# A change to a kernel

A Trainium2 kernel in Tile for eight cores. Each change is traced through the code before it is run; then its result is given, and at the end why.

## The inputs

From the reference program:

~~~python
kernel_name = 'mk_xattn_ffn_d1_seqx_r4_a539ad'
_drawn_inputs = setup_float32
def setup_float32(seed: int=0):
    np.random.seed(seed)
    _w = jnp.asarray
    def _rec_inputs():
        import jax
        import jax.numpy as jnp
        _rk = jax.random.key(0)
        x = 0.0003765 + 1 * jax.random.normal(jax.random.fold_in(_rk, 1), (8, 256, 512), jnp.float32)
        _lenS = 256 - jax.random.randint(jax.random.fold_in(_rk, 7), (8,), 0, max(1, 256 // 4) + 1, jnp.int32)
        _lenS2 = 256 - jax.random.randint(jax.random.fold_in(_rk, 8), (8,), 0, max(1, 256 // 4) + 1, jnp.int32)
        _ctx_2048P = jax.random.normal(jax.random.fold_in(_rk, 11), (8, 16, 512), jnp.float32)
        _ctx_2048c = jax.random.dirichlet(jax.random.fold_in(_rk, 511), 0.3 * jnp.ones((16,), jnp.float32), (8, 256))
        _ctx_2048t = jnp.einsum('bsk,bkd->bsd', _ctx_2048c, _ctx_2048P)
        _ctx_2048t = _ctx_2048t * jax.lax.rsqrt(jnp.mean(jnp.square(_ctx_2048t)) + 1e-12) * 0.953939
        ctx_2048 = -0.000292821 + 1.00034 * (_ctx_2048t + 0.3 * jax.random.normal(jax.random.fold_in(_rk, 611), (8, 256, 512), jnp.float32))
        return (x, ctx_2048)
    x, ctx_2048 = _rec_inputs()
    def _L0_xattn_setup():
        import jax, jax.numpy as jnp
        import numpy as np
        key = jax.random.key(0)
        k1, k2, k3, k4, k5 = jax.random.split(key, 5)
        B, D_MODEL, L = (2, 256, 512)
        HEAD_DIM = 8
        H = D_MODEL // HEAD_DIM
        return {'k': jax.random.normal(k1, (B, D_MODEL, L), dtype=jnp.float32), 'v': jax.random.normal(k2, (B, D_MODEL, L), dtype=jnp.float32), 'q': jax.random.normal(k3, (B, D_MODEL, L), dtype=jnp.float32), 'ssm_kernel': jax.random.normal(k4, (H, L), dtype=jnp.float32), 'D': jax.random.normal(k5, (H,), dtype=jnp.float32), 'head_dim': HEAD_DIM}
    _L0_xattn_all = _L0_xattn_setup()
    _L0_xattn_in = {k: v for k, v in _L0_xattn_all.items() if k in ('ssm_kernel', 'D')}
    del _L0_xattn_all
    def _L0_ffn_setup():
        import jax, jax.numpy as jnp
        import numpy as np
        HIDDEN = 512
        INTER = 2048
        BATCH, LOCAL_SEQ = (2, 1024)
        key = jax.random.key(0)
        k1, k2, k3 = jax.random.split(key, 3)
        h_shard = jax.random.normal(k1, (BATCH, LOCAL_SEQ, HIDDEN), dtype=jnp.float32)
        w_gate_up = jax.random.normal(k2, (2 * INTER, HIDDEN), dtype=jnp.float32) * 0.02
        w_down = jax.random.normal(k3, (HIDDEN, INTER), dtype=jnp.float32) * 0.02
        return {'h_shard': h_shard, 'w_gate_up': w_gate_up, 'w_down': w_down}
    _L0_ffn_all = _L0_ffn_setup()
    _L0_ffn_in = {k: v for k, v in _L0_ffn_all.items() if k in ('w_gate_up', 'w_down')}
    del _L0_ffn_all
    return {'x': x, 'ctx_2048': ctx_2048, 'L0_xattn_ssm_kernel': _L0_xattn_in['ssm_kernel'], 'L0_xattn_D': _L0_xattn_in['D'], 'L0_ffn_w_gate_up': _L0_ffn_in['w_gate_up'], 'L0_ffn_w_down': _L0_ffn_in['w_down']}
def setup_float32(seed=0):
    import zlib
    import numpy as np
    out = dict(_drawn_inputs(seed))
    spreads = {}
    factors = {'L0_ffn_w_gate_up': 8.0, 'L0_ffn_w_down': 8.0}
    for name, (base, spread) in spreads.items():
        noise = np.random.default_rng([zlib.crc32(name.encode()), seed]).standard_normal(out[name].shape)
        drawn = base * np.exp(spread * noise) if base else spread * noise
        out[name] = jnp.asarray(drawn.astype(out[name].dtype))
    for name, factor in factors.items():
        out[name] = (out[name] * factor).astype(out[name].dtype)
    return out
def setup_inputs():
    return {k: jnp.asarray(v).astype(jnp.bfloat16) for k, v in setup_float32(0).items()}
~~~

## The kernel

This version passes the check below.

~~~python
import concourse.bass as bass
from concourse import mybir
from concourse.masks import make_identity
BF16 = mybir.dt.bfloat16
F32 = mybir.dt.float32
ALU = mybir.AluOpType
ACTF = mybir.ActivationFunctionType
EPS = 1e-5
GROUPS = [list(range(8))]
def input_shard_spec():
    ax = ("core_a", "core_b", "hbm")
    return {
        "x": (None, ax, None),
        "ctx_2048": (None, ax, None),
        "L0_xattn_ssm_kernel": (ax, None),
        "L0_xattn_D": (ax,),
        "L0_ffn_w_gate_up": (ax, None),
        "L0_ffn_w_down": (None, ax),
    }
def raw(ap, offset, dims):
    return bass.AP(tensor=ap.tensor, offset=ap.offset + offset, ap=[list(ap.ap[0])] + dims)
def kernel(tc, ins, outs):
    nc = tc.nc
    out = outs[0]
    x = ins["x"][:, :, :].rearrange("(t b) q l -> t q b l", t=2)
    ctx = ins["ctx_2048"][:, :, :].rearrange("(t b) q l -> t q b l", t=2)
    sk, dd = ins["L0_xattn_ssm_kernel"], ins["L0_xattn_D"]
    wgu = ins["L0_ffn_w_gate_up"][:, :].rearrange("(c p) h -> c p h", p=128)
    wd = ins["L0_ffn_w_down"][:, :].rearrange("(c p) i -> p c i", p=128)
    E = mybir.EngineType
    with tc.manual_schedule(engines={E.PE, E.Activation, E.DVE, E.Pool, E.SP}), tc.sbuf_pool(name="sbuf", bufs=1) as sb, tc.psum_pool(name="psum", bufs=1) as ps, \
            tc.tile_pool(name="dram", bufs=1, space=bass.MemoryType.DRAM) as dr:
        def tile(name, shape, dt=BF16, **kw):
            return sb.tile(shape, dt, name=name, **kw)
        def bank(name, shape, dt, tag, bufs):
            return ps.tile(shape, dt, name=name, tag=tag, bufs=bufs)
        ident = tile("ident", [128, 128])
        ctx_sb = [tile(f"ctx{t}", [128, 512]) for t in range(2)]
        x_sb = [tile(f"x{t}", [128, 512]) for t in range(2)]
        wg_sb = [tile(f"wg{c}", [128, 512]) for c in range(4)]
        wd_sb = tile("wd_sb", [128, 4, 256])
        d_bc = tile("d_bc", [128, 4])
        zero = tile("zero", [128, 512])
        pad = dr.tile([4, 256], BF16, name="pad")
        toepA = tile("toepA", [128, 4, 384])
        toep0 = tile("toep0", [128, 4, 128])
        mhalf = tile("mhalf", [128, 1], F32)
        scr = tile("scr", [128, 1])
        z4 = tile("z4", [4, 128])
        nc.gpsimd.memset(z4[:], 0.0)
        nc.vector.memset(zero[:], 0.0)
        ska, pa = sk[:], pad[:]
        nc.sync.dma_start(out=ctx_sb[0][:], in_=ctx[0])
        nc.sync.dma_start(out=pad[:, 128:256], in_=sk[:, 0:128])
        nc.sync.dma_start(out=x_sb[0][:], in_=x[0])
        nc.sync.dma_start(out=wg_sb[0][:], in_=wgu[0])
        nc.sync.dma_start(out=toepA[:], in_=bass.AP(tensor=ska.tensor, offset=ska.offset + 1,
                                                    ap=[[1, 128], [512, 4], [1, 384]]))
        nc.gpsimd.dma_start(out=pad[:, 0:128], in_=z4[:])
        make_identity(nc, ident[:])
        nc.gpsimd.dma_start(out=d_bc[:], in_=bass.AP(tensor=dd[:].tensor, offset=dd[:].offset, ap=[[0, 128], [1, 4]]))
        nc.gpsimd.memset(mhalf[:], -0.5)
        nc.scalar.activation(scr[:], zero[:, 0:1], ACTF.Silu)
        nc.scalar.dma_start(out=toep0[:], in_=bass.AP(tensor=pa.tensor, offset=pa.offset + 1,
                                                      ap=[[1, 128], [256, 4], [1, 128]]))
        nc.sync.dma_start(out=wg_sb[1][:], in_=wgu[1])
        nc.sync.dma_start(out=ctx_sb[1][:], in_=ctx[1])
        for c in range(2, 4):
            nc.sync.dma_start(out=wg_sb[c][:], in_=wgu[c])
        nc.sync.dma_start(out=x_sb[1][:], in_=x[1])
        nc.sync.dma_start(out=wd_sb[:], in_=wd)
        wp = bank("wp", [128, 512], F32, "yp", 3)
        def warm(n, cols=512):
            for _ in range(n):
                nc.tensor.matmul(wp[:, 0:cols], zero[:, 0:128], zero[:, 0:cols], start=True, stop=True)
        wgT = [tile(f"wgT{c}", [128, 4, 128]) for c in range(4)]
        wdT = tile("wdT", [128, 2, 512])
        wgA = [tile(f"wgA{c}", [128, 8, 512]) for c in range(4)]
        wdA = tile("wdA", [128, 8, 1024])
        cols = [(0, 0, 512), (1, 0, 256), (1, 256, 256)]
        every = [tile(f"every{k}", [128, 8, n]) for k, (_, _, n) in enumerate(cols)]
        fin = [tile(f"fin{k}", [128, n]) for k, (_, _, n) in enumerate(cols)]
        k2 = [tile(f"k2_{t}", [128, 16, 64]) for t in range(2)]
        q2 = [tile(f"q2_{t}", [128, 16, 64]) for t in range(2)]
        kv = [tile(f"kv_{t}", [128, 16, 144]) for t in range(2)]
        x2 = [tile(f"x2_{t}", [128, 512], F32) for t in range(2)]
        xnT = [tile(f"xnT_{t}", [128, 4, 128]) for t in range(2)]
        hT = [tile(f"hT_{t}", [128, 16, 128]) for t in range(2)]
        with tc.collective(replica_groups=GROUPS, sems=8,
                           shared_outs=[a[:] for a in wgA] + [wdA[:]] + [e[:] for e in every]) as cc:
            def broadcast(k, dst, src):
                inc = cc.remote_dma_broadcast_einops(dst, src, remote_sem=cc.sems[k], repeat="R p f -> S p R f")
                cc.wait_inc(cc.sems[k], inc, acquire=[dst])
            def transpose4(src):
                pt = bank("pt", [128, 4, 128], BF16, "mix", 3)
                for b in range(4):
                    nc.tensor.transpose(pt[:, b, :], src(b), ident[:])
                return pt
            def rstd(stats, tag):
                mv = tile(f"mv{tag}", [128, 2], F32)
                ve = tile(f"ve{tag}", [128, 1], F32)
                rs = tile(f"rs{tag}", [128, 1], F32)
                nc.vector.bn_aggr(out=mv[:], in_=stats)
                nc.vector.tensor_scalar(out=ve[:], in0=mv[:, 1:2], scalar1=EPS, scalar2=None, op0=ALU.add)
                nc.gpsimd.tensor_tensor(out=rs[:], in0=ve[:], in1=mhalf[:], op=ALU.pow)
                return mv, rs
            V, A, G = nc.vector, nc.scalar, nc.gpsimd
            S = {}
            def k_rev(t, eng):
                S["cr", t] = tile(f"cr{t}", [128, 4, 128])
                eng.tensor_copy(out=S["cr", t][:], in_=raw(ctx_sb[t][:], 127, [[128, 4], [-1, 128]]))
            def k_tr(t):
                pt = transpose4(lambda b: S["cr", t][:, b, :])
                S["k", t] = pt[:].rearrange("p a (h e) -> p (a h) e", h=4)
            def k_main(t):
                V.tensor_copy(out=k2[t][:, :, 0:32], in_=S["k", t])
            def k_dup(t):
                A.copy(out=k2[t][:, :, 32:48], in_=S["k", t][:, :, 0:16])
            def k_sq(t):
                A.activation(kv[t][:, :, 0:32], k2[t][:, :, 0:32], ACTF.Square)
            def k_mul(t, d, eng):
                n = 32 if d < 4 else 16
                eng.tensor_mul(out=kv[t][:, :, d * 32:d * 32 + n], in0=k2[t][:, :, 0:n], in1=k2[t][:, :, d * 4:d * 4 + n])
            def q_stats(t):
                st = tile(f"sta{t}", [128, 6], F32)
                V.bn_stats(out=st[:], in_=x_sb[t][:])
                S["q", t] = rstd(st[:], f"a{t}")
            def q_norm(t):
                mv, rs = S["q", t]
                S["qn", t] = tile(f"qn{t}", [128, 512])
                V.tensor_scalar(out=S["qn", t][:], in0=x_sb[t][:], scalar1=mv[:, 0:1], scalar2=rs[:],
                                op0=ALU.subtract, op1=ALU.mult)
            def q_tr(t):
                pt = transpose4(lambda b: S["qn", t][:, b * 128:(b + 1) * 128])
                S["qt", t] = pt[:].rearrange("p a (h e) -> p (a h) e", h=4)
            def q_copy(t, half, copy):
                copy(out=q2[t][:, :, half * 32:half * 32 + 32], in_=S["qt", t])
            def w_tr(c):
                S["w", c] = transpose4(lambda b: wg_sb[c][:, b * 128:(b + 1) * 128])
            def w_send(c, copy):
                copy(out=wgT[c][:], in_=S["w", c][:])
                broadcast(c, wgA[c][:], wgT[c][:].rearrange("p a b -> p (a b)"))
            def wd_tr(i):
                S["wd", i] = transpose4(lambda b: wd_sb[:, b, i * 128:(i + 1) * 128])
            def wd_copy(i, copy):
                copy(out=wdT[:, i], in_=S["wd", i][:].rearrange("p a b -> p (a b)"))
            def wd_send():
                broadcast(4, wdA[:], wdT[:].rearrange("p a b -> p (a b)"))
            def toep_diag():
                dI = tile("dI", [128, 4, 128])
                d3 = raw(d_bc[:], 0, [[1, 4], [0, 128]])
                G.tensor_mul(out=dI[:], in0=raw(ident[:], 127, [[0, 4], [-1, 128]]), in1=d3)
                S["dI"] = dI
            def toep_add():
                V.tensor_add(out=toep0[:], in0=toep0[:], in1=S["dI"][:])
            def conv(t, lb, part):
                if part != 1:
                    S["yp", t, lb] = []
                for hp in range(2):
                    if part != 1:
                        S["yp", t, lb].append(bank("yp", [128, 2, 144], F32, "yp", 3))
                    yp = S["yp", t, lb][hp]
                    for hh in range(2):
                        h = hp * 2 + hh
                        for s in range(lb + 1):
                            if (s == lb and part == 0) or (s < lb and part == 1):
                                continue
                            w = toep0[:, h, :] if s == lb else toepA[:, h, (lb - s - 1) * 128:(lb - s) * 128]
                            nc.tensor.matmul(yp[:, hh, :], w, kv[t][:, s * 4 + h, :], start=(hh == 0 and s == 0), stop=(s == lb),
                                             skip_group_check=True)
            def evac(t, lb):
                ys = tile("ys", [128, 4, 4, 48], tag="ys", bufs=4)
                S["y", t, lb] = ys
                for hp in range(2):
                    yp = S["yp", t, lb][hp]
                    hs = slice(2 * hp, 2 * hp + 2)
                    v = yp[:, :, 0:128].rearrange("p h (d e) -> p h d e", d=4)
                    A.copy(out=ys[:, hs, :, 16:48], in_=v)
                    A.copy(out=ys[:, hs, 1:4, 4:16], in_=v[:, :, 1:4, 20:32])
            def prod4(t, lb):
                pr = tile("pr", [128, 8, 128], tag="pr", bufs=5)
                S["pr", t, lb] = pr
                q = q2[t][:, lb * 4:lb * 4 + 4, :]
                for hp in range(2):
                    V.tensor_mul(out=raw(pr[:], 512 + hp * 64, [[32, 2], [16, 2], [1, 16]]),
                                 in0=raw(q, hp * 128 + 16, [[64, 2], [16, 2], [1, 16]]),
                                 in1=raw(S["yp", t, lb][hp][:], 128, [[144, 2], [0, 2], [1, 16]]))
            def prod(t, lb):
                ys = S["y", t, lb]
                pr = S["pr", t, lb]
                q, y, p = q2[t][:, lb * 4:lb * 4 + 4, :], ys[:], pr[:]
                V.tensor_mul(out=raw(p, 0, [[128, 4], [32, 4], [1, 32]]),
                             in0=raw(q, 32, [[-4, 4], [64, 4], [1, 32]]),
                             in1=raw(y, 16, [[44, 4], [192, 4], [1, 32]]))
                V.tensor_mul(out=raw(p, 640, [[128, 3], [32, 4], [1, 32]]),
                             in0=raw(q, 4, [[4, 3], [64, 4], [1, 32]]),
                             in1=raw(y, 64, [[48, 3], [192, 4], [1, 32]]))
            def acc_x(t, half):
                S["acc", t, half] = bank("acc", [128, 256], F32, "acc", 2)
                nc.tensor.matmul(S["acc", t, half][:], ident[:], x_sb[t][:, half * 256:(half + 1) * 256],
                                 start=True, stop=False, skip_group_check=True)
            def red(t, lb):
                acc, col = S["acc", t, lb // 2], (lb % 2) * 128
                for m in range(8):
                    nc.tensor.matmul(acc[:, col:col + 128], S["pr", t, lb][:, m, :], ident[:], start=False,
                                     stop=(m == 7), skip_group_check=True)
            def n_stats(t, half):
                if ("st", t) not in S:
                    S["st", t] = tile(f"stb{t}", [128, 2, 6], F32)
                V.bn_stats(out=S["st", t][:, half, :], in_=S["acc", t, half][:])
            def n_rstd(t):
                S["n", t] = rstd(S["st", t][:], f"b{t}")
            def n_norm(t):
                mv, rs = S["n", t]
                nm = tile(f"nm{t}", [128, 1], F32)
                xn = tile(f"xn{t}", [128, 512])
                S["xn", t] = xn
                V.scalar_tensor_tensor(out=nm[:], in0=mv[:, 0:1], scalar=-1.0, in1=rs[:], op0=ALU.mult, op1=ALU.mult)
                A.activation(xn[:, 256:512], S["acc", t, 1][:], ACTF.Identity, bias=nm[:], scale=rs[:])
                V.tensor_scalar(out=xn[:, 0:256], in0=S["acc", t, 0][:], scalar1=mv[:, 0:1], scalar2=rs[:],
                                op0=ALU.subtract, op1=ALU.mult)
            def n_tr(t):
                pt = transpose4(lambda b: S["xn", t][:, b * 128:(b + 1) * 128])
                A.copy(out=xnT[t][:, 0:2], in_=pt[:, 0:2])
                V.tensor_copy(out=xnT[t][:, 2:4], in_=pt[:, 2:4])
            def n_keep(t):
                for half in range(2):
                    A.copy(out=x2[t][:, half * 256:(half + 1) * 256], in_=S["acc", t, half][:])
            def gate_up(t, g):
                c, gp = g // 2, g % 2
                gu = bank("gu", [128, 2, 2, 128], F32, "mix", 3)
                for u in range(2):
                    for j in range(2):
                        for hb in range(4):
                            nc.tensor.matmul(gu[:, u, j, :], wgA[c][:, 2 * gp + j + 4 * u, hb * 128:(hb + 1) * 128],
                                             xnT[t][:, hb, :], start=(hb == 0), stop=(hb == 3))
                sg = tile("sg", [128, 2, 128], tag="sg", bufs=3)
                A.activation(sg[:], gu[:, 0], ACTF.Silu)
                s = c * 4 + gp * 2
                V.tensor_mul(out=hT[t][:, s:s + 2, :], in0=sg[:], in1=gu[:, 1])
            def down(k):
                t, lo, n = cols[k]
                dn = bank("dn", [128, n], F32, "acc", 2)
                for s in range(16):
                    ib = (s % 4) * 4 + s // 4
                    o = (ib % 2) * 512 + lo
                    nc.tensor.matmul(dn[:], hT[t][:, s, :], wdA[:, ib // 2, o:o + n], start=(s == 0), stop=(s == 15))
                V.tensor_add(out=fin[k][:], in0=dn[:], in1=x2[t][:, lo:lo + n])
                broadcast(5 + k, every[k][:], fin[k][:])
                dst = out[t * 4:t * 4 + 4, :, lo:lo + n].rearrange("b (r q) l -> q b r l", r=8)
                nc.sync.dma_start(out=dst, in_=every[k][:])
            VC, AC, GC = V.tensor_copy, A.copy, G.tensor_copy
            warm(5)
            k_rev(0, V)
            k_tr(0)
            q_stats(0)
            toep_diag()
            k_main(0)
            k_dup(0)
            warm(4)
            k_mul(0, 4, G)
            k_sq(0)
            for d in (1, 2, 3):
                k_mul(0, d, V)
            w_tr(0)
            w_send(0, AC)
            conv(0, 3, 0)
            q_norm(0)
            w_tr(1)
            w_send(1, AC)
            q_tr(0)
            toep_add()
            conv(0, 3, 1)
            q_copy(0, 0, VC)
            q_copy(0, 1, VC)
            k_rev(1, G)
            w_tr(2)
            w_send(2, AC)
            k_tr(1)
            evac(0, 3)
            acc_x(0, 1)
            acc_x(0, 0)
            conv(0, 2, 2)
            k_main(1)
            prod4(0, 3)
            prod(0, 3)
            evac(0, 2)
            conv(0, 1, 2)
            k_dup(1)
            prod4(0, 2)
            prod(0, 2)
            evac(0, 1)
            red(0, 3)
            conv(0, 0, 2)
            prod4(0, 1)
            prod(0, 1)
            red(0, 2)
            evac(0, 0)
            n_stats(0, 1)
            k_mul(1, 4, G)
            w_tr(3)
            prod4(0, 0)
            k_sq(1)
            prod(0, 0)
            red(0, 1)
            q_stats(1)
            k_mul(1, 1, V)
            k_mul(1, 3, G)
            k_mul(1, 2, V)
            q_norm(1)
            q_tr(1)
            red(0, 0)
            n_stats(0, 0)
            n_rstd(0)
            w_send(3, AC)
            conv(1, 3, 2)
            q_copy(1, 0, VC)
            q_copy(1, 1, VC)
            n_norm(0)
            evac(1, 3)
            n_tr(0)
            prod4(1, 3)
            n_keep(0)
            conv(1, 2, 2)
            gate_up(0, 0)
            acc_x(1, 1)
            acc_x(1, 0)
            evac(1, 2)
            prod(1, 3)
            prod4(1, 2)
            conv(1, 1, 2)
            gate_up(0, 1)
            evac(1, 1)
            prod4(1, 1)
            prod(1, 2)
            conv(1, 0, 2)
            red(1, 3)
            wd_tr(0)
            wd_copy(0, AC)
            prod(1, 1)
            gate_up(0, 2)
            evac(1, 0)
            red(1, 2)
            n_stats(1, 1)
            wd_tr(1)
            wd_copy(1, AC)
            wd_send()
            prod4(1, 0)
            prod(1, 0)
            gate_up(0, 3)
            red(1, 1)
            red(1, 0)
            gate_up(0, 4)
            n_stats(1, 0)
            n_rstd(1)
            gate_up(0, 5)
            n_norm(1)
            gate_up(0, 6)
            n_tr(1)
            n_keep(1)
            gate_up(0, 7)
            for g in range(4):
                gate_up(1, g)
            down(0)
            for g in range(4, 8):
                gate_up(1, g)
            down(1)
            down(2)
~~~

## The check

Each version is built for the chip and then run in the instruction-level simulator with its race detector on. The run must end, and the outputs must be finite and agree with the reference within bounds. A version can fail by a data race, a semaphore race, a deadlock, NaN or inf, wrong values, a read of memory that it has not written, or a refusal by the build. The simulator fills memory that was never written with NaN and refuses most reads of bytes that still belong to an earlier tile. Tile gives a tile its slot at its first write; tiles of one tag take their slots in the order in which the code first writes them, while other ready work may be reordered; a deadlock over slots is found when the kernel is built. The race detector takes semaphore waits and drains, with what follows from them, as order. Queue order serves between TensorE's matmuls and transposes, except in the row-tile case below; on another engine it does not order a compute instruction's write after an earlier compute instruction's read, whatever the distance. It also counts as data races, when nothing orders them, two engines on one PSUM bank and 32-partition quadrant, reads included; two matmuls from different row tiles of one tiling mode into one bank and quadrant; and two Pool instructions in which different Q7 cores both read or both write the same 16 partitions, the cores being counted from each operand's start partition. A wait on an engine's compute instruction covers its earlier compute instructions. Most reads of SBUF or PSUM bytes last written under another tensor's name are refused, padding included.

## Change 1, to the kernel above

~~~diff
--- before.py
+++ after.py
@@ -6,6 +6,7 @@
 ALU = mybir.AluOpType
 ACTF = mybir.ActivationFunctionType
 EPS = 1e-5
+MIX, YP = 3, 3
 GROUPS = [list(range(8))]
 def input_shard_spec():
     ax = ("core_a", "core_b", "hbm")
@@ -52,24 +53,24 @@
         ska, pa = sk[:], pad[:]
         nc.sync.dma_start(out=ctx_sb[0][:], in_=ctx[0])
         nc.sync.dma_start(out=pad[:, 128:256], in_=sk[:, 0:128])
-        nc.sync.dma_start(out=x_sb[0][:], in_=x[0])
-        nc.sync.dma_start(out=wg_sb[0][:], in_=wgu[0])
+        nc.sync.dma_start(out=d_bc[:], in_=bass.AP(tensor=dd[:].tensor, offset=dd[:].offset, ap=[[0, 128], [1, 4]]))
         nc.sync.dma_start(out=toepA[:], in_=bass.AP(tensor=ska.tensor, offset=ska.offset + 1,
                                                     ap=[[1, 128], [512, 4], [1, 384]]))
+        nc.sync.dma_start(out=x_sb[0][:], in_=x[0])
         nc.gpsimd.dma_start(out=pad[:, 0:128], in_=z4[:])
         make_identity(nc, ident[:])
-        nc.gpsimd.dma_start(out=d_bc[:], in_=bass.AP(tensor=dd[:].tensor, offset=dd[:].offset, ap=[[0, 128], [1, 4]]))
         nc.gpsimd.memset(mhalf[:], -0.5)
         nc.scalar.activation(scr[:], zero[:, 0:1], ACTF.Silu)
         nc.scalar.dma_start(out=toep0[:], in_=bass.AP(tensor=pa.tensor, offset=pa.offset + 1,
                                                       ap=[[1, 128], [256, 4], [1, 128]]))
-        nc.sync.dma_start(out=wg_sb[1][:], in_=wgu[1])
         nc.sync.dma_start(out=ctx_sb[1][:], in_=ctx[1])
+        for c in range(2):
+            nc.sync.dma_start(out=wg_sb[c][:], in_=wgu[c])
+        nc.sync.dma_start(out=x_sb[1][:], in_=x[1])
         for c in range(2, 4):
             nc.sync.dma_start(out=wg_sb[c][:], in_=wgu[c])
-        nc.sync.dma_start(out=x_sb[1][:], in_=x[1])
         nc.sync.dma_start(out=wd_sb[:], in_=wd)
-        wp = bank("wp", [128, 512], F32, "yp", 3)
+        wp = bank("wp", [128, 512], F32, "yp", YP)
         def warm(n, cols=512):
             for _ in range(n):
                 nc.tensor.matmul(wp[:, 0:cols], zero[:, 0:128], zero[:, 0:cols], start=True, stop=True)
@@ -91,278 +92,414 @@
             def broadcast(k, dst, src):
                 inc = cc.remote_dma_broadcast_einops(dst, src, remote_sem=cc.sems[k], repeat="R p f -> S p R f")
                 cc.wait_inc(cc.sems[k], inc, acquire=[dst])
-            def transpose4(src):
-                pt = bank("pt", [128, 4, 128], BF16, "mix", 3)
-                for b in range(4):
+            def transpose(src, n=4):
+                pt = bank("pt", [128, n, 128], BF16, "mix", MIX)
+                for b in range(n):
                     nc.tensor.transpose(pt[:, b, :], src(b), ident[:])
                 return pt
-            def rstd(stats, tag):
-                mv = tile(f"mv{tag}", [128, 2], F32)
-                ve = tile(f"ve{tag}", [128, 1], F32)
-                rs = tile(f"rs{tag}", [128, 1], F32)
-                nc.vector.bn_aggr(out=mv[:], in_=stats)
-                nc.vector.tensor_scalar(out=ve[:], in0=mv[:, 1:2], scalar1=EPS, scalar2=None, op0=ALU.add)
-                nc.gpsimd.tensor_tensor(out=rs[:], in0=ve[:], in1=mhalf[:], op=ALU.pow)
-                return mv, rs
             V, A, G = nc.vector, nc.scalar, nc.gpsimd
+            VC, AC, GC = V.tensor_copy, A.copy, G.tensor_copy
             S = {}
             def k_rev(t, eng):
                 S["cr", t] = tile(f"cr{t}", [128, 4, 128])
                 eng.tensor_copy(out=S["cr", t][:], in_=raw(ctx_sb[t][:], 127, [[128, 4], [-1, 128]]))
             def k_tr(t):
-                pt = transpose4(lambda b: S["cr", t][:, b, :])
+                pt = transpose(lambda b: S["cr", t][:, b, :])
                 S["k", t] = pt[:].rearrange("p a (h e) -> p (a h) e", h=4)
             def k_main(t):
                 V.tensor_copy(out=k2[t][:, :, 0:32], in_=S["k", t])
             def k_dup(t):
-                A.copy(out=k2[t][:, :, 32:48], in_=S["k", t][:, :, 0:16])
+                V.tensor_copy(out=k2[t][:, :, 32:48], in_=S["k", t][:, :, 0:16])
             def k_sq(t):
                 A.activation(kv[t][:, :, 0:32], k2[t][:, :, 0:32], ACTF.Square)
             def k_mul(t, d, eng):
                 n = 32 if d < 4 else 16
                 eng.tensor_mul(out=kv[t][:, :, d * 32:d * 32 + n], in0=k2[t][:, :, 0:n], in1=k2[t][:, :, d * 4:d * 4 + n])
+            def aggr(name, t, stats):
+                S[name, t] = tile(f"mv{name}{t}", [128, 2], F32)
+                V.bn_aggr(out=S[name, t][:], in_=stats)
+            def add_eps(name, t):
+                S[name + "v", t] = tile(f"ve{name}{t}", [128, 1], F32)
+                V.tensor_scalar(out=S[name + "v", t][:], in0=S[name, t][:, 1:2], scalar1=EPS, scalar2=None, op0=ALU.add)
+            def rsqrt(name, t):
+                S[name + "r", t] = tile(f"rs{name}{t}", [128, 1], F32)
+                G.tensor_tensor(out=S[name + "r", t][:], in0=S[name + "v", t][:], in1=mhalf[:], op=ALU.pow)
             def q_stats(t):
-                st = tile(f"sta{t}", [128, 6], F32)
-                V.bn_stats(out=st[:], in_=x_sb[t][:])
-                S["q", t] = rstd(st[:], f"a{t}")
+                S["qs", t] = tile(f"sta{t}", [128, 6], F32)
+                V.bn_stats(out=S["qs", t][:], in_=x_sb[t][:])
+            def q_aggr(t):
+                aggr("q", t, S["qs", t][:])
+            def q_eps(t):
+                add_eps("q", t)
+            def q_pow(t):
+                rsqrt("q", t)
             def q_norm(t):
-                mv, rs = S["q", t]
                 S["qn", t] = tile(f"qn{t}", [128, 512])
-                V.tensor_scalar(out=S["qn", t][:], in0=x_sb[t][:], scalar1=mv[:, 0:1], scalar2=rs[:],
+                V.tensor_scalar(out=S["qn", t][:], in0=x_sb[t][:], scalar1=S["q", t][:, 0:1], scalar2=S["qr", t][:],
                                 op0=ALU.subtract, op1=ALU.mult)
             def q_tr(t):
-                pt = transpose4(lambda b: S["qn", t][:, b * 128:(b + 1) * 128])
+                pt = transpose(lambda b: S["qn", t][:, b * 128:(b + 1) * 128])
                 S["qt", t] = pt[:].rearrange("p a (h e) -> p (a h) e", h=4)
             def q_copy(t, half, copy):
                 copy(out=q2[t][:, :, half * 32:half * 32 + 32], in_=S["qt", t])
             def w_tr(c):
-                S["w", c] = transpose4(lambda b: wg_sb[c][:, b * 128:(b + 1) * 128])
-            def w_send(c, copy):
+                S["w", c] = transpose(lambda b: wg_sb[c][:, b * 128:(b + 1) * 128])
+            def w_copy(c, copy):
                 copy(out=wgT[c][:], in_=S["w", c][:])
+            def w_send(c):
                 broadcast(c, wgA[c][:], wgT[c][:].rearrange("p a b -> p (a b)"))
             def wd_tr(i):
-                S["wd", i] = transpose4(lambda b: wd_sb[:, b, i * 128:(i + 1) * 128])
+                S["wd", i] = transpose(lambda b: wd_sb[:, b, i * 128:(i + 1) * 128])
             def wd_copy(i, copy):
                 copy(out=wdT[:, i], in_=S["wd", i][:].rearrange("p a b -> p (a b)"))
             def wd_send():
                 broadcast(4, wdA[:], wdT[:].rearrange("p a b -> p (a b)"))
             def toep_diag():
-                dI = tile("dI", [128, 4, 128])
-                d3 = raw(d_bc[:], 0, [[1, 4], [0, 128]])
-                G.tensor_mul(out=dI[:], in0=raw(ident[:], 127, [[0, 4], [-1, 128]]), in1=d3)
-                S["dI"] = dI
+                S["dI"] = tile("dI", [128, 4, 128])
+                G.tensor_mul(out=S["dI"][:], in0=raw(ident[:], 127, [[0, 4], [-1, 128]]),
+                             in1=raw(d_bc[:], 0, [[1, 4], [0, 128]]))
             def toep_add():
                 V.tensor_add(out=toep0[:], in0=toep0[:], in1=S["dI"][:])
-            def conv(t, lb, part):
+            def conv(t, lb, hp, part):
                 if part != 1:
-                    S["yp", t, lb] = []
-                for hp in range(2):
-                    if part != 1:
-                        S["yp", t, lb].append(bank("yp", [128, 2, 144], F32, "yp", 3))
-                    yp = S["yp", t, lb][hp]
-                    for hh in range(2):
-                        h = hp * 2 + hh
-                        for s in range(lb + 1):
-                            if (s == lb and part == 0) or (s < lb and part == 1):
-                                continue
-                            w = toep0[:, h, :] if s == lb else toepA[:, h, (lb - s - 1) * 128:(lb - s) * 128]
-                            nc.tensor.matmul(yp[:, hh, :], w, kv[t][:, s * 4 + h, :], start=(hh == 0 and s == 0), stop=(s == lb),
-                                             skip_group_check=True)
-            def evac(t, lb):
-                ys = tile("ys", [128, 4, 4, 48], tag="ys", bufs=4)
-                S["y", t, lb] = ys
-                for hp in range(2):
-                    yp = S["yp", t, lb][hp]
-                    hs = slice(2 * hp, 2 * hp + 2)
-                    v = yp[:, :, 0:128].rearrange("p h (d e) -> p h d e", d=4)
-                    A.copy(out=ys[:, hs, :, 16:48], in_=v)
-                    A.copy(out=ys[:, hs, 1:4, 4:16], in_=v[:, :, 1:4, 20:32])
-            def prod4(t, lb):
-                pr = tile("pr", [128, 8, 128], tag="pr", bufs=5)
-                S["pr", t, lb] = pr
-                q = q2[t][:, lb * 4:lb * 4 + 4, :]
-                for hp in range(2):
-                    V.tensor_mul(out=raw(pr[:], 512 + hp * 64, [[32, 2], [16, 2], [1, 16]]),
-                                 in0=raw(q, hp * 128 + 16, [[64, 2], [16, 2], [1, 16]]),
-                                 in1=raw(S["yp", t, lb][hp][:], 128, [[144, 2], [0, 2], [1, 16]]))
-            def prod(t, lb):
-                ys = S["y", t, lb]
+                    S["yp", t, lb, hp] = bank("yp", [128, 2, 144], F32, "yp", YP)
+                yp = S["yp", t, lb, hp]
+                for hh in range(2):
+                    h = hp * 2 + hh
+                    for s in range(lb + 1):
+                        if (s == lb and part == 0) or (s < lb and part == 1):
+                            continue
+                        w = toep0[:, h, :] if s == lb else toepA[:, h, (lb - s - 1) * 128:(lb - s) * 128]
+                        nc.tensor.matmul(yp[:, hh, :], w, kv[t][:, s * 4 + h, :], start=(hh == 0 and s == 0),
+                                         stop=(s == lb), skip_group_check=True)
+            def evac(t, lb, hp, copy):
+                if hp == 0:
+                    S["ys", t, lb] = tile("ys", [128, 4, 4, 48], tag="ys", bufs=5)
+                    S["y4", t, lb] = tile("y4", [128, 4, 16], tag="y4", bufs=5)
+                ys, y4, yp = S["ys", t, lb], S["y4", t, lb], S["yp", t, lb, hp]
+                hs = slice(2 * hp, 2 * hp + 2)
+                v = yp[:, :, 0:128].rearrange("p h (d e) -> p h d e", d=4)
+                copy(out=ys[:, hs, :, 16:48], in_=v)
+                copy(out=ys[:, hs, 1:4, 4:16], in_=v[:, :, 1:4, 20:32])
+                copy(out=y4[:, hs, :], in_=yp[:, :, 128:144])
+            def terms(t, lb):
+                if ("pr", t, lb) not in S:
+                    S["pr", t, lb] = tile("pr", [128, 8, 128], tag="pr", bufs=5)
+                return S["pr", t, lb][:], q2[t][:, lb * 4:lb * 4 + 4, :]
+            def prod(t, lb, side):
+                (p, q), y = terms(t, lb), S["ys", t, lb][:]
+                if side == 0:
+                    V.tensor_mul(out=raw(p, 0, [[128, 4], [32, 4], [1, 32]]),
+                                 in0=raw(q, 32, [[-4, 4], [64, 4], [1, 32]]),
+                                 in1=raw(y, 16, [[44, 4], [192, 4], [1, 32]]))
+                else:
+                    V.tensor_mul(out=raw(p, 640, [[128, 3], [32, 4], [1, 32]]),
+                                 in0=raw(q, 4, [[4, 3], [64, 4], [1, 32]]),
+                                 in1=raw(y, 64, [[48, 3], [192, 4], [1, 32]]))
+            def prod4(t, lb, eng):
+                p, q = terms(t, lb)
+                eng.tensor_mul(out=raw(p, 512, [[32, 4], [16, 2], [1, 16]]),
+                               in0=raw(q, 16, [[64, 4], [16, 2], [1, 16]]),
+                               in1=raw(S["y4", t, lb][:], 0, [[16, 4], [0, 2], [1, 16]]))
+            def padd(t, lb, eng):
+                S["sum", t, lb] = tile("psum4", [128, 4, 128], tag="psum4", bufs=4)
                 pr = S["pr", t, lb]
-                q, y, p = q2[t][:, lb * 4:lb * 4 + 4, :], ys[:], pr[:]
-                V.tensor_mul(out=raw(p, 0, [[128, 4], [32, 4], [1, 32]]),
-                             in0=raw(q, 32, [[-4, 4], [64, 4], [1, 32]]),
-                             in1=raw(y, 16, [[44, 4], [192, 4], [1, 32]]))
-                V.tensor_mul(out=raw(p, 640, [[128, 3], [32, 4], [1, 32]]),
-                             in0=raw(q, 4, [[4, 3], [64, 4], [1, 32]]),
-                             in1=raw(y, 64, [[48, 3], [192, 4], [1, 32]]))
+                eng.tensor_add(out=S["sum", t, lb][:], in0=pr[:, 0:4, :], in1=pr[:, 4:8, :])
             def acc_x(t, half):
                 S["acc", t, half] = bank("acc", [128, 256], F32, "acc", 2)
                 nc.tensor.matmul(S["acc", t, half][:], ident[:], x_sb[t][:, half * 256:(half + 1) * 256],
                                  start=True, stop=False, skip_group_check=True)
             def red(t, lb):
                 acc, col = S["acc", t, lb // 2], (lb % 2) * 128
-                for m in range(8):
-                    nc.tensor.matmul(acc[:, col:col + 128], S["pr", t, lb][:, m, :], ident[:], start=False,
-                                     stop=(m == 7), skip_group_check=True)
+                src, n = (S["sum", t, lb], 4) if ("sum", t, lb) in S else (S["pr", t, lb], 8)
+                for m in range(n):
+                    nc.tensor.matmul(acc[:, col:col + 128], src[:, m, :], ident[:], start=False,
+                                     stop=(m == n - 1), skip_group_check=True)
             def n_stats(t, half):
-                if ("st", t) not in S:
-                    S["st", t] = tile(f"stb{t}", [128, 2, 6], F32)
-                V.bn_stats(out=S["st", t][:, half, :], in_=S["acc", t, half][:])
-            def n_rstd(t):
-                S["n", t] = rstd(S["st", t][:], f"b{t}")
-            def n_norm(t):
-                mv, rs = S["n", t]
-                nm = tile(f"nm{t}", [128, 1], F32)
-                xn = tile(f"xn{t}", [128, 512])
-                S["xn", t] = xn
-                V.scalar_tensor_tensor(out=nm[:], in0=mv[:, 0:1], scalar=-1.0, in1=rs[:], op0=ALU.mult, op1=ALU.mult)
-                A.activation(xn[:, 256:512], S["acc", t, 1][:], ACTF.Identity, bias=nm[:], scale=rs[:])
-                V.tensor_scalar(out=xn[:, 0:256], in0=S["acc", t, 0][:], scalar1=mv[:, 0:1], scalar2=rs[:],
-                                op0=ALU.subtract, op1=ALU.mult)
-            def n_tr(t):
-                pt = transpose4(lambda b: S["xn", t][:, b * 128:(b + 1) * 128])
-                A.copy(out=xnT[t][:, 0:2], in_=pt[:, 0:2])
-                V.tensor_copy(out=xnT[t][:, 2:4], in_=pt[:, 2:4])
-            def n_keep(t):
-                for half in range(2):
-                    A.copy(out=x2[t][:, half * 256:(half + 1) * 256], in_=S["acc", t, half][:])
+                if ("ns", t) not in S:
+                    S["ns", t] = tile(f"stb{t}", [128, 2, 6], F32)
+                V.bn_stats(out=S["ns", t][:, half, :], in_=S["acc", t, half][:])
+            def n_aggr(t):
+                aggr("n", t, S["ns", t][:])
+            def n_eps(t):
+                add_eps("n", t)
+            def n_pow(t):
+                rsqrt("n", t)
+            def n_nm(t):
+                S["nm", t] = tile(f"nm{t}", [128, 1], F32)
+                V.scalar_tensor_tensor(out=S["nm", t][:], in0=S["n", t][:, 0:1], scalar=-1.0, in1=S["nr", t][:],
+                                       op0=ALU.mult, op1=ALU.mult)
+            def n_norm(t, half):
+                if ("xn", t) not in S:
+                    S["xn", t] = tile(f"xn{t}", [128, 512])
+                dst, acc, rs = S["xn", t][:, half * 256:(half + 1) * 256], S["acc", t, half], S["nr", t]
+                if half:
+                    A.activation(dst, acc[:], ACTF.Identity, bias=S["nm", t][:], scale=rs[:])
+                else:
+                    V.tensor_scalar(out=dst, in0=acc[:], scalar1=S["n", t][:, 0:1], scalar2=rs[:],
+                                    op0=ALU.subtract, op1=ALU.mult)
+            def n_tr(t, half):
+                S["nt", t, half] = transpose(lambda b: S["xn", t][:, half * 256 + b * 128:half * 256 + (b + 1) * 128], 2)
+            def xn_copy(t, half, copy):
+                copy(out=xnT[t][:, 2 * half:2 * half + 2], in_=S["nt", t, half][:])
+            def n_keep(t, half):
+                A.copy(out=x2[t][:, half * 256:(half + 1) * 256], in_=S["acc", t, half][:])
             def gate_up(t, g):
                 c, gp = g // 2, g % 2
-                gu = bank("gu", [128, 2, 2, 128], F32, "mix", 3)
+                gu = S["gu", t, g] = bank("gu", [128, 2, 2, 128], F32, "mix", MIX)
                 for u in range(2):
                     for j in range(2):
                         for hb in range(4):
                             nc.tensor.matmul(gu[:, u, j, :], wgA[c][:, 2 * gp + j + 4 * u, hb * 128:(hb + 1) * 128],
                                              xnT[t][:, hb, :], start=(hb == 0), stop=(hb == 3))
-                sg = tile("sg", [128, 2, 128], tag="sg", bufs=3)
-                A.activation(sg[:], gu[:, 0], ACTF.Silu)
-                s = c * 4 + gp * 2
-                V.tensor_mul(out=hT[t][:, s:s + 2, :], in0=sg[:], in1=gu[:, 1])
+            def g_silu(t, g):
+                S["sg", t, g] = tile("sg", [128, 2, 128], tag="sg", bufs=3)
+                A.activation(S["sg", t, g][:], S["gu", t, g][:, 0], ACTF.Silu)
+            def g_mul(t, g):
+                V.tensor_mul(out=hT[t][:, 2 * g:2 * g + 2, :], in0=S["sg", t, g][:], in1=S["gu", t, g][:, 1])
             def down(k):
                 t, lo, n = cols[k]
-                dn = bank("dn", [128, n], F32, "acc", 2)
+                dn = S["dn", k] = bank("dn", [128, n], F32, "acc", 2)
                 for s in range(16):
                     ib = (s % 4) * 4 + s // 4
                     o = (ib % 2) * 512 + lo
                     nc.tensor.matmul(dn[:], hT[t][:, s, :], wdA[:, ib // 2, o:o + n], start=(s == 0), stop=(s == 15))
-                V.tensor_add(out=fin[k][:], in0=dn[:], in1=x2[t][:, lo:lo + n])
+            def fin_add(k):
+                t, lo, n = cols[k]
+                V.tensor_add(out=fin[k][:], in0=S["dn", k][:], in1=x2[t][:, lo:lo + n])
+            def fin_send(k):
+                t, lo, n = cols[k]
                 broadcast(5 + k, every[k][:], fin[k][:])
                 dst = out[t * 4:t * 4 + 4, :, lo:lo + n].rearrange("b (r q) l -> q b r l", r=8)
                 nc.sync.dma_start(out=dst, in_=every[k][:])
-            VC, AC, GC = V.tensor_copy, A.copy, G.tensor_copy
-            warm(5)
+            warm(1, 256)
+            warm(1, 256)
+            warm(1, 256)
+            warm(1, 256)
+            warm(1, 256)
+            warm(1, 256)
+            warm(1, 256)
+            warm(1, 256)
+            warm(1, 256)
+            warm(1, 256)
             k_rev(0, V)
+            warm(1, 256)
+            toep_diag()
+            warm(1, 256)
             k_tr(0)
-            q_stats(0)
-            toep_diag()
+            warm(1, 256)
             k_main(0)
+            warm(1, 256)
+            warm(1, 256)
+            warm(1, 256)
             k_dup(0)
-            warm(4)
             k_mul(0, 4, G)
             k_sq(0)
-            for d in (1, 2, 3):
-                k_mul(0, d, V)
-            w_tr(0)
-            w_send(0, AC)
-            conv(0, 3, 0)
-            q_norm(0)
-            w_tr(1)
-            w_send(1, AC)
-            q_tr(0)
-            toep_add()
-            conv(0, 3, 1)
-            q_copy(0, 0, VC)
-            q_copy(0, 1, VC)
-            k_rev(1, G)
-            w_tr(2)
-            w_send(2, AC)
-            k_tr(1)
-            evac(0, 3)
+            warm(1, 256)
+            k_mul(0, 1, V)
+            warm(1, 256)
+            warm(1, 256)
+            k_mul(0, 2, V)
             acc_x(0, 1)
             acc_x(0, 0)
-            conv(0, 2, 2)
+            k_mul(0, 3, V)
+            q_stats(0)
+            conv(0, 3, 0, 0)
+            k_rev(1, G)
+            conv(0, 3, 1, 0)
+            toep_add()
+            q_aggr(0)
+            w_tr(0)
+            q_eps(0)
+            w_tr(1)
+            q_pow(0)
+            q_stats(1)
+            w_copy(0, AC)
+            conv(0, 2, 0, 2)
+            w_copy(1, AC)
+            conv(0, 3, 0, 1)
+            q_norm(0)
+            w_send(0)
+            conv(0, 3, 1, 1)
+            w_tr(2)
+            q_aggr(1)
+            evac(0, 3, 0, AC)
+            q_eps(1)
+            q_tr(0)
+            k_tr(1)
+            evac(0, 3, 1, AC)
+            q_copy(0, 0, VC)
+            q_pow(1)
+            conv(0, 2, 1, 2)
             k_main(1)
-            prod4(0, 3)
-            prod(0, 3)
-            evac(0, 2)
-            conv(0, 1, 2)
+            evac(0, 2, 0, AC)
+            conv(0, 1, 0, 2)
+            w_send(1)
+            q_copy(0, 1, VC)
+            k_mul(1, 4, G)
+            evac(0, 2, 1, AC)
+            conv(0, 1, 1, 2)
             k_dup(1)
-            prod4(0, 2)
-            prod(0, 2)
-            evac(0, 1)
+            prod(0, 3, 0)
+            w_tr(3)
+            evac(0, 1, 0, AC)
+            prod(0, 2, 0)
+            conv(0, 0, 0, 2)
+            wd_tr(0)
+            evac(0, 1, 1, AC)
+            prod(0, 3, 1)
+            conv(0, 0, 1, 2)
+            prod(0, 2, 1)
+            evac(0, 0, 0, AC)
+            prod(0, 1, 0)
+            evac(0, 0, 1, AC)
+            prod(0, 1, 1)
+            prod4(0, 3, V)
+            prod4(0, 2, V)
+            w_copy(2, AC)
             red(0, 3)
-            conv(0, 0, 2)
-            prod4(0, 1)
-            prod(0, 1)
+            prod4(0, 1, V)
+            prod(0, 0, 0)
+            w_copy(3, AC)
+            prod(0, 0, 1)
+            w_send(2)
             red(0, 2)
-            evac(0, 0)
+            prod4(0, 0, V)
+            k_sq(1)
+            k_mul(1, 1, V)
+            w_send(3)
+            red(0, 1)
             n_stats(0, 1)
-            k_mul(1, 4, G)
-            w_tr(3)
-            prod4(0, 0)
-            k_sq(1)
-            prod(0, 0)
-            red(0, 1)
-            q_stats(1)
-            k_mul(1, 1, V)
-            k_mul(1, 3, G)
+            wd_copy(0, AC)
+            red(0, 0)
             k_mul(1, 2, V)
+            k_mul(1, 3, V)
+            wd_tr(1)
             q_norm(1)
+            conv(1, 3, 0, 2)
+            wd_copy(1, AC)
+            n_stats(0, 0)
             q_tr(1)
-            red(0, 0)
-            n_stats(0, 0)
-            n_rstd(0)
-            w_send(3, AC)
-            conv(1, 3, 2)
+            n_aggr(0)
+            wd_send()
+            evac(1, 3, 0, AC)
+            n_eps(0)
+            conv(1, 3, 1, 2)
+            n_pow(0)
             q_copy(1, 0, VC)
+            conv(1, 2, 0, 2)
             q_copy(1, 1, VC)
-            n_norm(0)
-            evac(1, 3)
-            n_tr(0)
-            prod4(1, 3)
-            n_keep(0)
-            conv(1, 2, 2)
+            evac(1, 3, 1, AC)
+            n_nm(0)
+            conv(1, 2, 1, 2)
+            n_norm(0, 0)
+            n_norm(0, 1)
+            conv(1, 1, 0, 2)
+            prod(1, 3, 0)
+            evac(1, 2, 0, AC)
+            n_tr(0, 0)
+            prod(1, 3, 1)
+            n_tr(0, 1)
+            prod4(1, 3, V)
+            evac(1, 2, 1, AC)
+            xn_copy(0, 0, VC)
+            conv(1, 1, 1, 2)
+            padd(1, 3, V)
+            xn_copy(0, 1, AC)
+            conv(1, 0, 0, 2)
+            prod(1, 2, 0)
+            evac(1, 1, 0, AC)
             gate_up(0, 0)
+            prod(1, 2, 1)
+            evac(1, 1, 1, AC)
+            prod4(1, 2, V)
+            padd(1, 2, V)
+            evac(1, 0, 0, AC)
+            prod(1, 1, 0)
+            conv(1, 0, 1, 2)
+            gate_up(0, 1)
+            n_keep(0, 0)
+            prod(1, 1, 1)
+            evac(1, 0, 1, AC)
+            prod4(1, 1, V)
+            padd(1, 1, V)
+            g_silu(0, 0)
+            prod(1, 0, 0)
+            n_keep(0, 1)
+            gate_up(0, 2)
+            g_silu(0, 1)
+            prod(1, 0, 1)
+            prod4(1, 0, V)
+            g_mul(0, 0)
+            padd(1, 0, V)
             acc_x(1, 1)
             acc_x(1, 0)
-            evac(1, 2)
-            prod(1, 3)
-            prod4(1, 2)
-            conv(1, 1, 2)
-            gate_up(0, 1)
-            evac(1, 1)
-            prod4(1, 1)
-            prod(1, 2)
-            conv(1, 0, 2)
+            g_silu(0, 2)
             red(1, 3)
-            wd_tr(0)
-            wd_copy(0, AC)
-            prod(1, 1)
-            gate_up(0, 2)
-            evac(1, 0)
+            g_mul(0, 1)
             red(1, 2)
+            g_mul(0, 2)
+            red(1, 1)
             n_stats(1, 1)
-            wd_tr(1)
-            wd_copy(1, AC)
-            wd_send()
-            prod4(1, 0)
-            prod(1, 0)
+            red(1, 0)
             gate_up(0, 3)
-            red(1, 1)
-            red(1, 0)
+            n_stats(1, 0)
+            n_aggr(1)
+            n_eps(1)
             gate_up(0, 4)
-            n_stats(1, 0)
-            n_rstd(1)
+            n_pow(1)
+            g_silu(0, 3)
+            g_mul(0, 3)
+            n_nm(1)
+            n_norm(1, 0)
             gate_up(0, 5)
-            n_norm(1)
+            n_norm(1, 1)
+            g_silu(0, 4)
+            n_keep(1, 0)
+            g_mul(0, 4)
+            n_tr(1, 1)
+            n_keep(1, 1)
+            g_silu(0, 5)
+            n_tr(1, 0)
+            xn_copy(1, 1, AC)
+            g_mul(0, 5)
             gate_up(0, 6)
-            n_tr(1)
-            n_keep(1)
+            xn_copy(1, 0, VC)
+            gate_up(1, 0)
+            g_silu(0, 6)
+            g_mul(0, 6)
+            gate_up(1, 1)
+            g_silu(1, 0)
+            g_mul(1, 0)
             gate_up(0, 7)
-            for g in range(4):
-                gate_up(1, g)
+            g_silu(1, 1)
+            g_mul(1, 1)
+            g_silu(0, 7)
+            g_mul(0, 7)
             down(0)
-            for g in range(4, 8):
-                gate_up(1, g)
+            gate_up(1, 2)
+            fin_add(0)
+            fin_send(0)
+            gate_up(1, 3)
+            g_silu(1, 2)
+            g_mul(1, 2)
+            gate_up(1, 4)
+            g_silu(1, 3)
+            g_mul(1, 3)
+            gate_up(1, 5)
+            g_silu(1, 4)
+            g_mul(1, 4)
+            gate_up(1, 6)
+            g_silu(1, 5)
+            g_mul(1, 5)
+            gate_up(1, 7)
+            g_silu(1, 6)
+            g_mul(1, 6)
+            g_silu(1, 7)
+            g_mul(1, 7)
+            down(2)
+            fin_add(2)
+            fin_send(2)
             down(1)
-            down(2)
+            fin_add(1)
+            fin_send(1)
~~~

### Trace

1. The diff, hunk by hunk.
- `MIX, YP = 3, 3` names the PSUM slot counts. With acc at 2 the total stays 8 banks.
- The loads are reordered, and `d_bc` moves from the Pool queue to SP.
- `transpose(src, n)` replaces `transpose4`, so "mix" tiles may be [128,2,128].
- `rstd` splits into `aggr`, `add_eps` and `rsqrt`. `k_dup` moves from ScalarE to VectorE.
- `conv` and `evac` are split per `hp`. `evac` gains the SBUF tile `y4` (5 slots), and `ys` goes from 4 to 5 slots.
- `prod` is split by side, `prod4` reads `y4`, and the new `padd` writes "psum4" (4 slots). `red` takes 4 or 8 terms.
- Norm, gate and down are split into smaller calls. The call list is rewritten, and `down(2)` precedes `down(1)`.

2. Loads. `d_bc` uses `[[0,128],[1,4]]` with bf16 on both sides. The Trainium skill's DMA page ties casts and accumulation to GpSimd, and this load does neither, so SP may issue it. `toep_diag` is traced after the load and reads `d_bc` under that name. The pad writes and the `toep0` load keep their relative order, and the read reaches at most element 127+1+127 = 255 of a 256-element row. The moved x, ctx and wg loads all precede their readers.

3. "yp" slots. Trace order is wp, 030, 031, 020, 021, 010, 011, 000, 001, 130, 131, 120, 121, 110, 111, 100, 101 (t, lb, hp).
- The last `warm` precedes `conv(0, 3, 0, 0)`, so wp is finished when 020 needs a third slot.
- 021 follows `evac(0, 3, 0, AC)` and `evac(0, 3, 1, AC)`.
- 010 follows the evacs of 031 and 020. 011 follows `evac(0, 2, 1, AC)`.
- In the middle, at 110, tiles 120 and 121 are still held while 130 and 131 have been evacuated, so three are live.
- At 101, the evacs of 100, 110 and 111 are already traced.
No wait points at a later instruction.

4. "mix" slots, three of them. `k_tr(0)`, `w_tr(0)` and `w_tr(1)` fill all three. `w_tr(2)` takes the one freed by `k_dup(0)`. `q_tr(0)` and `k_tr(1)` take those freed by `w_copy(0)` and `w_copy(1)`.
Then `w_tr(3)` comes while `w_tr(2)` is unread: `w_copy(2, AC)` stands after `evac(0, 0, 1, AC)`, which needs a conv behind `w_tr(3)` on TensorE. Can this cycle close? Only if `w_tr(3)` must have the slot of `w_tr(2)`. Slots come from the free pool at first write, and `q_copy(0, 1, VC)` and `k_dup(1)` are both traced earlier, so two others come free. `w_tr(3)` and `wd_tr(0)` take them.
All three are now held. The next writer is `wd_tr(1)`, after `w_copy(2)`, `w_copy(3)` and `wd_copy(0)`. Those wait on ScalarE only for evacs and `k_sq(1)`, whose inputs stand before `wd_tr(1)`. The suspicion closes on those copies, given the free pool.

5. "mix", the rest. `q_tr(1)` and `n_tr(0, 0)` find the readers of the earlier tiles traced, and at `n_tr(0, 1)` only the tile of `n_tr(0, 0)` is still unread. `gate_up(0, 2)` makes three live gu tiles, since both `xn_copy(0, ...)` are earlier. `gate_up(0, 3)` follows `g_mul(0, 2)`. `n_tr(1, 0)` makes three live with gu 05 and the other transpose, after `g_mul(0, 4)`. `gate_up(0, 6)` follows `g_mul(0, 5)` and `xn_copy(1, 1, AC)`. The last trips have at most three live. "acc" has two slots: `acc_x(1, *)` follows both `n_keep(0, *)`, `down(0)` follows both `n_keep(1, *)`, and `down(1)` as third follows `fin_add(0)`.

6. PSUM accumulation. In `conv`, `start=(hh == 0 and s == 0)` is one clear per bank. For 030 part 0, hh=0 s=0 clears, hh=1 s=0 finds clear bits and overwrites, and part 1 adds s=3 with start False. For lb=0, s=0 with hh=0 is the start. The Trainium skill's PSUM page allows this for disjoint columns. `conv(0, 2, 0, 2)` is interleaved, but in its own bank. `acc_x` starts over all 256 columns, and `red` only adds. Does `conv(0, 2, 0, 2)` read `toep0` before the diagonal is added? `toep_add()` is traced before it.

7. Convolution inputs. `kv[0]` columns 0:144 come from `k_sq(0)` and `k_mul(0, 1..4)`, all before `conv(0, 3, 0, 0)`. For d=3, `k2` 12:44 needs `k_dup`, which comes earlier. For t=1, `k_mul(1, 4, G)` precedes `k_dup(1)` but reads only 0:16 and 16:32. The other four are traced before `conv(1, 3, 0, 2)`.

8. `ys` and `y4`. Side 0 starts at 16, 60, 104 and 148, i.e. columns 16, 12, 8 and 4 of d=0..3, each 32 long. Written are 16:48 for all d and 4:16 for d=1..3, so unwritten bytes are never touched. Side 1 reads 16:48 of d=1..3. `y4[:, hs, :]` fills both halves before `prod4`. Its strides `[[16,4],[0,2],[1,16]]` give each head's 16 values twice, equal to the old per-hp form (hp*64 = two heads of 32 on the output, hp*128 = two of 64 on q). Slots: `evac(1, 2, 0, AC)`, the sixth tile, follows every reader of lb=3, t=0.

9. `pr` and `psum4`. `pr` has 8 tiles in 5 slots; the sixth, `prod(1, 2, 0)`, follows `red(0, 3)`. Terms 0-3, 4 and 5-7 cover all 1024 columns before `padd` or `red`. Is the sum kept? `padd` adds term m to m+4 and `red` sums four, so the total agrees apart from one additional bf16 rounding, small beside the bf16 products. All four `padd` calls precede their `red`, and four sums fit four slots. VectorE gets two SBUF inputs that both start at partition 0, so the quadrant hazard does not apply.

10. Bank sharing. `k_main` and `k_dup` are now both VectorE. `prod4` no longer reads PSUM. `n_norm(t, 0)` on VectorE and `n_keep` on ScalarE read one bank, as do `g_silu` and `g_mul`; Tile's bank tracker serializes same-bank pairs, and `sg` also orders the latter. GpSimd gets no PSUM operand: its new `tensor_tensor` calls touch only `ve`, `mhalf` and `rs`.

11. Norm and tail. `n_stats(0, 1)` follows `red(0, 3)` and `red(0, 2)`; `n_stats(0, 0)` follows `red(0, 0)`; t=1 is alike. `n_nm` precedes `n_norm(t, 1)`. Both `xn_copy` calls precede the first `gate_up` of their t. In `g_mul`, `2*g` equals the old `c*4+gp*2`. Every `hT` slice is traced before its `down`: `g_mul(0, 7)` before `down(0)`, `g_mul(1, 7)` before `down(2)`. The dictionary keys "q", "qs", "qv", "qr", "qn", "qt", "n", "ns", "nv", "nr", "nm" and "nt" do not collide.

12. Collective. Each `broadcast(k, ...)` keeps its own `cc.sems[k]` and its own destination. Both `wd_copy` calls precede `wd_send()`. k=7 now goes before k=6 on every core alike, and no send depends on a later one. The internals of `wait_inc` are not printed; only the order changed.

13. Weighing. SBUF growth is about 6 KiB on a total far below the limit. No certain fault was met. The riskiest new access is the first write of `w_tr(3)` while `w_tr(2)` is unread; the earlier `q_copy(0, 1, VC)` and `k_dup(1)` close it by freeing slots. A smaller remaining doubt is the additional rounding in `padd`. The forecast is that the version passes.

Verdict before the run: it passes the check (chance of passing: 85 in 100).

### Result

The version passed the check.

## Why change 1 passed

A near version read memory that it had not written, or went out of bounds:

~~~text
concourse.bass_interp.WorkerFailure: Worker process crashed during simulation: 1 (exit code 1), 3 (exit code 1), 5 (exit code 1), 7 (exit code 1)
Worker 1 raised RuntimeError: Attempt to read data for sbuf tensor hT_0_171 (id: 49) accessed memory that's uninitialized
(The other workers' errors are in this exception's `raised`, and on stderr.)
~~~

From that version to this one:

~~~diff
--- before.py
+++ after.py
@@ -475,7 +475,7 @@
             g_silu(1, 1)
             g_mul(1, 1)
-            down(0)
             g_silu(0, 7)
             g_mul(0, 7)
+            down(0)
             gate_up(1, 2)
             fin_add(0)
@@ -496,10 +496,10 @@
             g_silu(1, 6)
             g_mul(1, 6)
-            down(2)
             g_silu(1, 7)
             g_mul(1, 7)
-            down(1)
+            down(2)
             fin_add(2)
             fin_send(2)
+            down(1)
             fin_add(1)
             fin_send(1)
~~~

The change could most easily have broken where `gate_up` was split. Before it, the `hT` write sat inside `gate_up`. Now `g_mul(t, g)` alone writes `hT[t][:, 2 * g:2 * g + 2, :]`, so g=7 writes slices 14 and 15. `down(k)` loops `for s in range(16)` and reads `hT[t][:, s, :]` up to slice 15. Tile traces dependencies in the order of the calls, and a read depends only on writes traced before it, so every `g_mul` of a t must stand before the first `down` of that t.

In this version `g_mul(0, 7)` stands directly before `down(0)`, and `g_mul(1, 7)` directly before `down(2)`, with `down(1)` later. All 16 slices of both tiles are written first.

The near version issued `down(0)` before `g_silu(0, 7)` and `g_mul(0, 7)`. Slices 14 and 15 of `hT[0]` then had no earlier writer, and the run reported `sbuf tensor hT_0_171` as "uninitialized". The message names the tensor but not the reader, which is likely the s=14 matmul of `down(0)`. The near version's `down(2)` before `g_mul(1, 7)` is the same fault on `hT[1]`; no run shows it on its own.

On a chip. No chip run of this version is shown, and a pass in the simulator leaves that open.

The trace in hindsight. The forecast was right, and step 11 decided it: it names `g_mul(0, 7)` before `down(0)` and `g_mul(1, 7)` before `down(2)`, the very pairs that the near version inverted. Step 13 ranks the `w_tr(3)` slot as the riskiest access, while the near fault lay in step 11. Step 4 assumed that a freed slot need not be the oldest, and step 12 left `wait_inc` unread; by default it holds no engine. The pass settles the doubts about slots, when the kernel is built, and in the simulator the doubt about the rounding in `padd`.

To carry over. When a helper that computed and stored a tile is split so that its store becomes a separate call, check that every store call stands before the first call that reads the whole tile, the last slice included.
